# A change to a kernel

A Trainium2 kernel in Tile. Each change is traced through the code before it is run; then its result is given, and at the end why.

## The inputs

From the reference program:

~~~python
kernel_name = 'mk_seq_postln_d4_jaxref_r4_6b13e6'
~~~

The reference program's inputs, by name, type and shape:

~~~text
L0_attn_x: float32 [2, 1024, 1024]
L0_attn_Wqk_w: float32 [256, 1024]
L0_attn_Wqk_b: float32 [256]
L0_attn_Wv_w: float32 [128, 1024]
L0_attn_Wv_b: float32 [128]
L0_attn_Wo_w: float32 [1024, 128]
L0_attn_Wo_b: float32 [1024]
L0_ffn_up: float32 [16, 64, 256]
L0_ffn_down: float32 [16, 256, 64]
L0_ffn_perm: int32 [1024]
L1_attn_conv_w: float32 [3, 1024, 768]
L1_attn_conv_b: float32 [768]
L1_attn_wq: float32 [256, 16, 64]
L1_attn_bq: float32 [16, 64]
L1_attn_wk: float32 [256, 16, 64]
L1_attn_bk: float32 [16, 64]
L1_attn_wv: float32 [256, 16, 64]
L1_attn_bv: float32 [16, 64]
L1_attn_wo: float32 [16, 64, 256]
L1_attn_bo: float32 [256]
L1_attn_proj_w: float32 [256, 1024]
L1_attn_proj_b: float32 [1024]
L1_ffn_weight: float32 [1024, 1024]
L1_ffn_bias: float32 [1024]
L1_ffn_gate_w: float32 [8, 1024]
L1_ffn_in_channel_scale: float32 [8, 1024]
L1_ffn_out_channel_scale: float32 [8, 1024]
L2_attn_in_proj_w: float32 [1024, 4096]
L2_attn_conv_w: float32 [2048, 4]
L2_attn_conv_b: float32 [2048]
L2_attn_x_proj_w: float32 [96, 2048]
L2_attn_dt_proj_w: float32 [2048, 64]
L2_attn_dt_bias: float32 [2048]
L2_attn_A_log: float32 [2048, 16]
L2_attn_D_param: float32 [2048]
L2_attn_out_proj_w: float32 [1024, 2048]
L2_attn_dt_ln_w: float32 [64]
L2_attn_B_ln_w: float32 [16]
L2_attn_C_ln_w: float32 [16]
L2_ffn_w_packed: int32 [1024, 512]
L2_ffn_w_scales: float32 [1024, 8]
L2_ffn_perm: int32 [1024]
L2_ffn_bias: float32 [1024]
L3_attn_Wqkv: float32 [1024, 768]
L3_attn_bqkv: float32 [768]
L3_attn_Wo: float32 [256, 1024]
L3_attn_bo: float32 [1024]
L3_ffn_base_W: float32 [1024, 1024]
L3_ffn_base_b: float32 [1024]
L3_ffn_router_W: float32 [15, 1024]
L3_ffn_router_b: float32 [15]
L3_ffn_A: float32 [8, 16, 1024]
L3_ffn_B: float32 [8, 1024, 16]
L3_ffn_expert_map: int32 [15]
~~~

## The kernel

This version passes the check below. Parts that the changes do not touch are left out, as marked.

~~~python
import math
from contextlib import ExitStack
import concourse.bass as bass
import concourse.tile as tile
from concourse import mybir
from concourse.masks import make_identity
F = mybir.dt.float32
I = mybir.dt.int32
R = mybir.dt.float32r
AF = mybir.ActivationFunctionType
ALU = mybir.AluOpType
AX = mybir.AxisListType
PSUM = bass.MemoryType.PSUM
DRAM = bass.MemoryType.DRAM
P = 128
B = 2
S = 1024
D = 1024
NT = S // P
KD = D // P
HALF = 512
WB = 8
class Net:
    def __init__(self, ctx, tc, ins, out):
# ... lines 25 to 27 left out
        self.wp = ctx.enter_context(tc.tile_pool(name="wp", bufs=WB))
        self.bp = ctx.enter_context(tc.tile_pool(name="bp", bufs=2))
        self.sp = ctx.enter_context(tc.tile_pool(name="sp", bufs=3))
        self.pp = ctx.enter_context(tc.tile_pool(name="pp", bufs=8, space=PSUM))
        self.dp = ctx.enter_context(tc.tile_pool(name="dp", bufs=1, space=DRAM))
# ... lines 33 to 39 left out
        self.ident = c.tile([P, P], F, name="ident")
# ... lines 41 to 43 left out
        self.one = c.tile([P, 1], F, name="one")
# ... lines 45 to 47 left out
    def nm(self, s):
        self.count += 1
        return f"{s}_{self.count}"
    def ps(self):
        return self.pp.tile([P, HALF], F, tag="ps", name=self.nm("ps"))
    def small(self, shape, tag, dtype=F):
        return self.sp.tile(shape, dtype, tag=tag, name=self.nm(tag))
    def w(self, src=None, rows=P):
        t = self.wp.tile([P, 1024], F, tag="w", name=self.nm("w"))
        if src is not None:
            n = src.shape[-1]
            self.nc.sync.dma_start(t[:rows, :n], src)
        return t
    def param(self, pool, name, shape, dtype=F):
        t = pool.tile(shape, dtype, name=self.nm(name))
        self.nc.sync.dma_start(t, self.i[name])
        return t
    def row(self, name):
        t = self.bp.tile([P, D], F, tag="row", name=self.nm("row"))
        self.nc.sync.dma_start(t, self.i[name].partition_broadcast(P))
        return t
    def evac(self, out, in_):
        self.evacs += 1
        if self.evacs % 2:
            self.nc.vector.tensor_copy(out, in_)
        else:
            self.nc.scalar.copy(out, in_)
    def mm(self, out, pairs):
        n = len(pairs)
        for j, (lhsT, rhs) in enumerate(pairs):
            self.nc.tensor.matmul(out, lhsT, rhs, start=j == 0, stop=j == n - 1)
    def xcols(self, k, t0, n):
        return self.xT[:, k, 1 + t0 : 1 + t0 + n]
    def load_x(self, b):
        for tt in range(NT):
            self.nc.sync.dma_start(self.x[:, tt, :], self.i["x"][b, tt * P : (tt + 1) * P, :])
            self.to_xT(tt)
    def to_xT(self, tt):
        nc = self.nc
        for g in range(2):
            p = self.ps()
            for j in range(4):
                k = 4 * g + j
                nc.tensor.transpose(p[:, j * P : (j + 1) * P], self.x[:, tt, k * P : (k + 1) * P], self.ident)
            self.evac(
                self.xT[:, 4 * g : 4 * g + 4, 1 + tt * P : 1 + (tt + 1) * P],
                p.rearrange("p (k t) -> p k t", k=4),
            )
    def add_row(self, row):
        for tt in range(NT):
            self.nc.gpsimd.tensor_tensor(self.x[:, tt, :], self.x[:, tt, :], row, ALU.add)
    def add_x(self, tt, half, p):
        xs = self.x[:, tt, half * HALF : (half + 1) * HALF]
        self.nc.vector.tensor_tensor(xs, xs, p, ALU.add)
    def ln(self, tt):
        self.ln_stats(tt)
        self.ln_roots([tt])
        self.ln_scale(tt)
    def ln_stats(self, tt):
        nc = self.nc
        st = self.small([P, 2, 6], "st")
        for h in range(2):
            nc.vector.bn_stats(st[:, h, :], self.x[:, tt, h * HALF : (h + 1) * HALF])
        nc.vector.bn_aggr(self.mv[:, tt, :], st.rearrange("p a b -> p (a b)"))
    def ln_roots(self, tts):
        nc = self.nc
        v, y = [t[:, tts[0] : tts[-1] + 1, 1] for t in (self.mv, self.rs)]
        nc.vector.tensor_scalar(v, v, 1e-5, None, ALU.add)
        self.rsqrt(y, v)
# ... lines 117 to 120 left out
        nc.scalar.activation(y, y, AF.Exp, scale=-0.5)
# ... lines 122 to 126 left out
    def ln_scale(self, tt):
        self.nc.vector.tensor_scalar(
            self.x[:, tt, :], self.x[:, tt, :], self.mv[:, tt, 0:1], self.rs[:, tt, 1:2], ALU.subtract, ALU.mult
        )
    def table(self):
        self.nc.scalar.preload_act_table_set("natural_log_exp_and_others")
    def softmax_rows(self, t, shape, tag):
        nc = self.nc
        p, a, n = shape
        m = self.small([p, a], tag + "m")
        nc.vector.tensor_reduce(m, t, AX.X, ALU.max)
        nc.vector.tensor_tensor(t, t, m.unsqueeze(2).to_broadcast(shape), ALU.subtract)
        nc.scalar.activation(t, t, AF.Exp)
        s = self.small([p, a], tag + "s")
        nc.vector.tensor_reduce(s, t, AX.X, ALU.add)
        r = self.small([p, a], tag + "r")
        nc.vector.reciprocal(r, s)
        nc.vector.tensor_tensor(t, t, r.unsqueeze(2).to_broadcast(shape), ALU.mult)
    def l0(self, b):
        nc, i = self.nc, self.i
        wqkv = [self.w(i["l0_wqkv"][j]) for j in range(3)]
        wo = self.w(i["l0_wo"])
        row = self.row("l0_bo")
# ... lines 150 to 152 left out
        xd, yd = [[self.dp.tile([D, HALF], F, name=self.nm(n)) for _ in range(2)] for n in ("xd", "yd")]
        with self.tc.tile_pool(name=self.nm("l0a"), bufs=1) as lp, self.tc.tile_pool(name=self.nm("l0b"), bufs=2) as tp:
# ... lines 155 to 194 left out
                def scores(g, qt, kh):
                    pss = [self.ps() for _ in range(4)]
                    for j in range(4):
                        r = slice(32 * j, 32 * j + 32)
                        nc.tensor.matmul(
                            pss[j], qT[g][th][r, qt * P : (qt + 1) * P], kT[g][kh][r, :], start=True, stop=True
                        )
                    return pss
# ... lines 203 to 220 left out
            def attend(th, extra):
                steps = [(g, kt) for g in range(2) for kt in range(NT)]
                pss, pts, po = {}, {}, {}
                def scores(n):
                    g, kt = steps[n]
                    pss[n] = [self.ps() for _ in range(4)]
                    for j in range(4):
                        r = slice(32 * j, 32 * j + 32)
                        nc.tensor.matmul(
                            pss[n][j], kT[g][kt // 4][r, kt % 4 * P : (kt % 4 + 1) * P], qT[g][th][r, :],
                            start=True, stop=True,
                        )
                def exps(n):
                    pts[n] = quad("pt")
                    for j, p in enumerate(pss.pop(n)):
                        nc.scalar.activation(pts[n][:, j, :], p, AF.Exp)
# ... lines 237 to 247 left out
                    oT = tp.tile([P, HALF], F, tag="oT", name=self.nm("oT"))
# ... lines 249 to 255 left out
                    on = tp.tile([P, 16, 16], F, tag="on", name=self.nm("on"))
# ... lines 257 to 264 left out
                N = len(steps)
# ... lines 266 to 368 left out
            def at(extra, n, f):
                extra.setdefault(n, []).append(f)
# ... lines 371 to 394 left out
    def l1_attn(self, b):
        nc, i = self.nc, self.i
        row = self.row("l1_projb")
        self.add_row(row)
        with self.tc.tile_pool(name=self.nm("l1a"), bufs=1) as lp, self.tc.tile_pool(name=self.nm("l1s"), bufs=2) as spool:
# ... lines 400 to 412 left out
            bv = self.row("l1_bv")
            qkv = lp.tile([P, 6, S], F, name=self.nm("qkv"))
            def conv(th, co, wt=None):
                w = {}
                def load():
                    w["w"] = [self.w(i["l1_conv"][co, tap]) for tap in range(3)]
                def call(tap, k):
# ... lines 420 to 431 left out
            for co in range(6):
                load, calls = conv(0, co)
# ... lines 434 to 439 left out
            kh = lp.tile([P, 8, HALF], F, name=self.nm("kh"))
            vh = lp.tile([P, 4, D], F, name=self.nm("vh"))
            def heads(th, ws):
                ts = slice(th * HALF, (th + 1) * HALF)
# ... lines 444 to 451 left out
                for tt in range(4):
                    for nh in range(2):
                        ns = slice(nh * HALF, (nh + 1) * HALF)
                        p = self.ps()
                        t0 = th * HALF + tt * P
                        self.mm(p, [(qkv[:, 4 + k, t0 : t0 + P], ws[4 + k][:, ns]) for k in range(2)])
                        nc.vector.tensor_tensor(vh[:, tt, ns], p, bv[:, ns], ALU.add)
            def attend(calls, per):
                units = [(tt, g) for tt in range(4) for g in range(2)]
                sc, st, pts = {}, {}, {}
                calls = list(calls)
                def other(n):
# ... lines 464 to 466 left out
                def scores(n):
# ... lines 468 to 481 left out
                def exps(n):
# ... lines 483 to 490 left out
                    for par in range(2):
                        s = spool.tile([P, 4, P], F, tag="s", bufs=4, name=self.nm("s"))
                        sm = self.small([P, 4], "l1s")
                        for j in range(4):
                            nc.scalar.activation(
                                s[:, j, :], sc[n][par][:, j * P : (j + 1) * P], AF.Exp, bias=nms[par][:, j : j + 1],
                                accum_out=sm[:, j : j + 1],
# ... lines 498 to 500 left out
                def weights(n, par):
                    s, sm = st[n][par]
# ... lines 503 to 505 left out
                def turn(n):
                    pts[n] = []
                    for s, _ in st.pop(n):
                        p = self.ps()
                        for j in range(4):
                            nc.tensor.transpose(p[:, j * P : (j + 1) * P], s[:, j, :], self.ident)
                        pt = spool.tile([P, HALF], F, tag="pt", bufs=4, name=self.nm("pt"))
                        nc.vector.tensor_copy(pt, p)
                        pts[n].append(pt)
# ... lines 515 to 529 left out
                N = len(units)
# ... lines 531 to 549 left out
            def join(th, wt):
# ... lines 551 to 575 left out
            def norm(tt):
                self.ln_scale(tt)
            def line(th, wt):
                calls = []
# ... lines 580 to 591 left out
            with self.tc.manual_schedule():
# ... lines 593 to 596 left out
                calls = []
# ... lines 598 to 601 left out
                wo = loads("l1_wo")
# ... lines 603 to 607 left out
                wo = loads("l1_wo")
# ... lines 609 to 612 left out
    def l1_ffn(self, b):
        nc, i = self.nc, self.i
        row = self.row("l1_fb")
        self.add_row(row)
        with self.tc.tile_pool(name=self.nm("l1f"), bufs=1) as lp, self.tc.tile_pool(name=self.nm("l1t"), bufs=2) as tp:
# ... lines 618 to 625 left out
            def route(th):
                p = self.ps()
                self.mm(p[:8, :], [(gate[:, k, :], self.xcols(k, th * HALF, HALF)) for k in range(KD)])
                lT = tp.tile([8, HALF], F, tag="lT", name=self.nm("lT"))
# ... lines 630 to 640 left out
            def scale_in(tt):
                hi, lo = parts[tt] = [tp.tile([P, KD, P], R, tag=t, name=self.nm(t)) for t in ("hi", "lo")]
                for g in range(2):
# ... lines 644 to 651 left out
                    xs = self.xT[:, ks, 1 + tt * P : 1 + (tt + 1) * P]
# ... lines 653 to 696 left out
    def l2_attn(self, b):
        nc, i = self.nc, self.i
        NCH, N, NR = 16, 16, 64
        NF = NR + 2 * N
        SL = 8 * NCH
        with (
            self.tc.tile_pool(name=self.nm("l2a"), bufs=1) as lp,
            self.tc.tile_pool(name=self.nm("l2q"), bufs=3) as qp,
            self.tc.tile_pool(name=self.nm("l2t"), bufs=2) as tp,
        ):
# ... lines 707 to 718 left out
            wd = [self.w(i["l2_dtw"][j], NR) for j in range(2)]
            w = self.w(i["l2_rep"])
            rep = lp.tile([P, 8, P], R, name=self.nm("rep"))
            nc.scalar.copy(rep.rearrange("p g n -> p (g n)"), w)
            hist = lp.tile([P, NCH, 3], F, name=self.nm("hist"))
            nc.gpsimd.memset(hist, 0.0)
            hst = lp.tile([P, NCH * N], F, name=self.nm("hst"))
            def tmp(tag, bufs=2, n=HALF):
                return tp.tile([P, n], F, tag=tag, bufs=bufs, name=self.nm(tag))
            def dram(tag, shape, dtype=F):
                return [[self.dp.tile(shape, dtype, name=self.nm(tag)) for _ in range(NCH)] for _ in range(2)]
# ... lines 730 to 735 stand in the diff
                late.setdefault(k, []).append((f, args))
            def l2_x(u, c, p):
                xp = tmp("xp", n=HALF + 3)
                nc.scalar.copy(xp[:, 0:3], hist[:, c, :])
                nc.scalar.copy(xp[:, 3:], p)
                nc.scalar.copy(hist[:, c, :], xp[:, HALF:])
                nc.scalar.activation(p, xp[:, 0:HALF], AF.Identity, scale=cw[:, c, 0:1], bias=cb[:, c : c + 1])
                return xp
# ... lines 744 to 755 stand in the diff
                    px[u] = self.ps()
                nc.tensor.matmul(
                    px[u][:NF, :], wx[:, c * NF : (c + 1) * NF], acc, start=c == 0, stop=c == NCH - 1
# ... lines 759 to 776 stand in the diff
                        p[:, tt * NF : (tt + 1) * NF], raw[:NF, tt * P : (tt + 1) * P], self.ident[:NF, :NF]
                    )
                pn = tmp("pn", 1, 4 * NF)
                nc.scalar.activation(pn, p[:, : 4 * NF], AF.Square)
                ss = self.small([P, 4, 3], "ss")
                parts = ((0, NR), (NR, N), (NR + N, N))
                pnv, pv = [t.rearrange("p (t f) -> p t f", f=NF) for t in (pn, p[:, : 4 * NF])]
                for j, (lo, n) in enumerate(parts):
                    nc.vector.tensor_reduce(ss[:, :, j], pnv[:, :, lo : lo + n], AX.X, ALU.add)
                nc.vector.tensor_scalar(ss[:, :, 0:1], ss[:, :, 0:1], 1.0 / NR, 1e-6, ALU.mult, ALU.add)
                nc.vector.tensor_scalar(ss[:, :, 1:3], ss[:, :, 1:3], 1.0 / N, 1e-6, ALU.mult, ALU.add)
                rr = self.small([P, 4, 3], "rr")
                self.rsqrt(rr, ss)
                for tt in range(4):
                    for j, (lo, n) in enumerate(parts):
                        nc.vector.scalar_tensor_tensor(
# ... lines 793 to 798 stand in the diff
                dbc = tp.tile([NF, HALF], F, tag="dbc", bufs=2, name=self.nm("dbc"))
                nc.scalar.copy(dbc, pT[:NF, :])
                bcd = self.dp.tile([2 * N, HALF], F, name=self.nm("bcd"))
                nc.sync.dma_start(bcd[:], dbc[NR:NF, :])
                br, cr = tmp("br"), tmp("cr", 1)
                for t, r0 in ((br, 0), (cr, N)):
                    nc.sync.dma_start(t, bcd[r0 : r0 + N, :].unsqueeze(1).to_broadcast([N, 8, HALF]))
                norms[u] = [dbc, br, cr, None]
            def l2_cr(u):
                norms[u][3] = self.ps()
                nc.scalar.copy(norms[u][3], norms[u][2])
            def l2_dt(u, c, k):
# ... lines 811 to 816 left out
                e, one, lg = tmp("e", 1), tmp("one", 1), tmp("lg", 1)
# ... lines 818 to 842 left out
                def load():
                    t = qp.tile([P, 2, HALF], F, tag="hl", bufs=2, name=self.nm("hl"))
                    for s in range(2):
                        nc.sync.dma_start(
                            t[64 * s : 64 * s + 64], hld[u][c][:, s, :].rearrange("(a r) t -> r a t", a=2)
                        )
                    hl[u, c] = t
# ... lines 850 to 854 left out
            def rows(k):
# ... lines 856 to 887 left out
            def states(k):
                u, c, q, _ = of(k)
# ... lines 890 to 896 left out
            def y_in(k):
                u, c = k // SL, k % SL // 8
                xc, sz = tmp("xs", 1), tmp("zs", 1)
                nc.sync.dma_start(xc, xcd[u][c][:])
                nc.sync.dma_start(sz, szd[u][c][:])
                return xc, sz
            def y_out(k, xc, sz):
                u, c = k // SL, k % SL // 8
                p = py.pop((u, c))
# ... lines 906 to 944 stand in the diff
                    wt = self.w(i["l2_out"][nh, c2])
                    y = self.w()[:, :HALF].rearrange("p (c t) -> p c t", c=2)
                    for cc in range(2):
                        nc.sync.dma_start(y[:, cc, :], yd[u][2 * c2 + cc][:, pr * 2 * P : (pr + 1) * 2 * P])
                    w["w", nh, pr, c2] = wt, y
                def call(nh, pr, c2, cc, t, now):
                    if c2 == 0 and cc == 0:
                        w[nh, pr, t] = self.ps()
                    p = w[nh, pr, t]
                    wt, y = w["w", nh, pr, c2]
                    last = c2 == NCH // 2 - 1 and cc == 1
                    nc.tensor.matmul(
                        p, y[:, cc, t * P : (t + 1) * P], wt[:, cc * HALF : (cc + 1) * HALF],
                        start=c2 == 0 and cc == 0, stop=last,
                    )
                    if last:
                        at(now + 1, self.add_x, 4 * u + 2 * pr + t, nh, p)
                gap = [(None,)] * 6
                return [
                    (
                        lambda v=(nh, pr, c2): load(*v),
                        gap * (c2 == 0) + [(call, nh, pr, c2, cc, t) for cc in range(2) for t in range(2)],
                    )
                    for pr in range(2) for nh in range(2) for c2 in range(NCH // 2)
# ... lines 969 to 995 stand in the diff
                            ahead.pop(0)[1]()
                        if taken < len(todo):
                            batch.append(todo[taken])
                            taken += 1
                    def pe(last=False):
                        while batch and (last or len(batch) > n - 1):
                            f, *args = batch.pop(0)
                            if f:
                                f(*args, k)
                    live = 0 <= k < 2 * SL
                    if 0 <= k + 6 < 2 * SL:
# ... lines 1007 to 1012 left out
                    for m in range(2):
# ... lines 1014 to 1019 left out
                        if k % 2 == 1 and 0 <= k - 2 < 2 * SL:
                            states(k - 2)
                        for f, args in late.pop(k, []):
                            f(*args)
                        pe(True)
                    if 0 <= k - 1 < 2 * SL:
                        times_c(k - 1)
                    if live and k % 8 == 4:
                        v = y_in(k)
                        at(k + 5, lambda k=k, v=v: y_out(k, *v))
# ... lines 1030 to 1065 stand in the diff
            self.wq = self.dp.tile([D, D], F, name=self.nm("wq"))
        idx = self.small([P, 2], "idx", I)
        nc.sync.dma_start(idx, i["l2_perm"][:, c, :])
        sc = self.w()
        for g in range(2):
            nc.sync.dma_start(sc[64 * g : 64 * g + 64, :], i["l2_scales"][2 * c + g].partition_broadcast(64))
        pk = self.w().bitcast(I)
        nc.sync.dma_start(pk, i["l2_packed"][c * P : (c + 1) * P, :])
        for s in range(2):
# ... lines 1075 to 1078 left out
            else:
                nc.vector.tensor_scalar(q, pk, 4, 15, ALU.logical_shift_right, ALU.bitwise_and)
            nc.vector.scalar_tensor_tensor(f, q, 8.0, sc, ALU.subtract, ALU.mult)
            nc.gpsimd.indirect_dma_start(
                out=self.wq[:],
                out_offset=bass.IndirectOffsetOnAxis(ap=idx[:, s : s + 1], axis=0),
# ... lines 1085 to 1183 stand in the diff
            mp = self.param(lp, "l3_map", [NR, 1], I)
            mf = lp.tile([NR, 1], F, name=self.nm("mf"))
            nc.vector.tensor_copy(mf, mp)
            ei = lp.tile([NR, 8, 16], I, name=self.nm("ei"))
            nc.gpsimd.iota(ei, pattern=[[1, 8], [0, 16]], base=0, channel_multiplier=0)
            oh = lp.tile([NR, P], F, name=self.nm("oh"))
            nc.vector.tensor_copy(oh, ei.rearrange("p a b -> p (a b)"))
            nc.vector.tensor_scalar(oh, oh, mf, None, ALU.is_equal)
            before = lp.tile([P, NR, NR], F, name=self.nm("before"))
            nc.gpsimd.memset(before, 1.0)
            nc.gpsimd.affine_select(
# ... lines 1195 to 1243 stand in the diff
                    self.mm(
                        p,
                        [(self.xcols(k, tt * P, P), wt[k][:, ns]) for k in range(KD)]
# ... lines 1247 to 1254 stand in the diff
        for b in range(B):
            net.load_x(b)
# ... lines 1257 to 1266 stand in the diff
    def rows(w, per):
        k, n = w.shape
        return c(w.reshape(k // (per * P), per, P, n).transpose(0, 2, 1, 3).reshape(-1, P, per * n))
    def cols(v):
        return c(v.reshape(-1, P).T)
    o = {"x": c(g("L0_attn_x"))}
    w = g("L0_attn_Wqk_w").reshape(P, 2, D)
    bias = g("L0_attn_Wqk_b").reshape(P, 2)
    w = [w[:, 0], w[:, 1], g("L0_attn_Wv_w")]
    o["l0_wqkv"] = np.concatenate([rows(t.T, 8) for t in w])
# ... lines 1277 to 1331 left out
def kernel(**inputs):
# ... lines 1333 to 1337 left out
    ins = {
# ... lines 1339 to 1346 left out
~~~

## The check

Each version is built for the chip and then run in the instruction-level simulator with its race detector on. The run must end, and the outputs must be finite and agree with the reference within bounds. A version can fail by a data race, a semaphore race, a deadlock, NaN or inf, wrong values, a read of memory that it has not written, or a refusal by the build. The simulator fills memory that was never written with NaN and refuses most reads of bytes that still belong to an earlier tile. Tile gives a tile its slot at its first write; tiles of one tag take their slots in the order in which the code first writes them, while other ready work may be reordered; a deadlock over slots is found when the kernel is built.

## Change 1, to the kernel above

~~~diff
--- before.py
+++ after.py
@@ -730,6 +730,7 @@
             xcd, szd, yd = [dram(t, [P, HALF]) for t in ("xcd", "szd", "yd")]
             dxd = dram("dxd", [32, 4, HALF])
             hld = dram("hld", [P, 2, HALF])
+            ZB = 3
             px, norms, hl, hs, dA, py = {}, {}, {}, {}, {}, {}
             late = {}
             def at(k, f, *args):
@@ -744,12 +745,10 @@
             def l2_taps(c, p, xp):
                 for k in range(1, 4):
                     nc.vector.scalar_tensor_tensor(p, xp[:, k : k + HALF], cw[:, c, k : k + 1], p, ALU.mult, ALU.add)
-            def l2_silu(u, c, p, zo):
+            def l2_silu(u, c, p):
                 acc = tmp("xo")
                 nc.scalar.activation(acc, p, AF.Silu)
-                nc.scalar.activation(zo, zo, AF.Silu)
                 nc.sync.dma_start(xcd[u][c][:], acc)
-                nc.sync.dma_start(szd[u][c][:], zo)
                 return acc
             def l2_px(u, c, acc):
                 if c == 0:
@@ -759,18 +758,15 @@
                 )
             def l2_in(u, c):
                 u0 = u * HALF
-                pz, p = self.ps(), self.ps()
-                for t, m in ((pz, 16), (p, 0)):
-                    w = self.w(i["l2_in"][m + c])
-                    self.mm(t, [(w[:, k * P : (k + 1) * P], self.xcols(k, u0, HALF)) for k in range(KD)])
+                p = self.ps()
+                w = self.w(i["l2_in"][c])
+                self.mm(p, [(w[:, k * P : (k + 1) * P], self.xcols(k, u0, HALF)) for k in range(KD)])
                 xp = l2_x(u, c, p)
-                zo = tmp("zo")
-                nc.scalar.copy(zo, pz)
                 l2_taps(c, p, xp)
-                l2_px(u, c, l2_silu(u, c, p, zo))
+                l2_px(u, c, l2_silu(u, c, p))
             def l2_norm(u):
                 raw = tmp("xo")
-                nc.scalar.copy(raw[:NF, :], px[u][:NF, :])
+                nc.scalar.copy(raw[:NF, :], px.pop(u)[:NF, :])
                 p = self.ps()
                 for tt in range(4):
                     nc.tensor.transpose(
@@ -793,6 +789,8 @@
                             pnv[:, tt, lo : lo + n], pv[:, tt, lo : lo + n], rr[:, tt, j : j + 1],
                             lnw[:, lo : lo + n], ALU.mult, ALU.mult,
                         )
+                return pnv
+            def l2_spread(u, pnv):
                 pT = self.ps()
                 for tt in range(4):
                     nc.tensor.transpose(pT[:NF, tt * P : (tt + 1) * P], pnv[:, tt, :], self.ident)
@@ -906,39 +904,61 @@
                 nc.vector.scalar_tensor_tensor(p, xc, dpar[:, c : c + 1], p, ALU.mult, ALU.add)
                 nc.vector.tensor_tensor(sz, sz, p, ALU.mult)
                 nc.sync.dma_start(yd[u][c][:], sz)
-            def ins(u, k0):
+            def ins(u):
                 def one(u, c):
                     u0 = u * HALF
                     w = {}
                     def load():
-                        for m in (16, 0):
-                            w[m] = self.w(i["l2_in"][m + c])
-                    def call(m, k, now):
+                        w["w"] = self.w(i["l2_in"][c])
+                    def call(k, now):
                         if k == 0:
-                            w[m, 0] = self.ps()
-                        p = w[m, 0]
+                            w["p"] = self.ps()
+                        p = w["p"]
                         nc.tensor.matmul(
-                            p, w[m][:, k * P : (k + 1) * P], self.xcols(k, u0, HALF), start=k == 0, stop=k == KD - 1
+                            p, w["w"][:, k * P : (k + 1) * P], self.xcols(k, u0, HALF), start=k == 0, stop=k == KD - 1
                         )
-                        if k == KD - 1 and m:
-                            def z():
-                                w["z"] = tmp("zo")
-                                nc.scalar.copy(w["z"], p)
-                            at(now + 1, z)
-                        elif k == KD - 1:
+                        if k == KD - 1:
                             def x():
                                 w["x"] = l2_x(u, c, p)
                             at(now + 1, x)
                             at(now + 2, lambda: l2_taps(c, p, w["x"]))
                             def s():
-                                w["s"] = l2_silu(u, c, p, w["z"])
-                                nc.scalar.preload_act_table_set("natural_log_exp_and_others")
+                                w["s"] = l2_silu(u, c, p)
+                                self.table()
                             at(now + 3, s)
                             at(now + 5, lambda: l2_px(u, c, w["s"]))
                             if c == NCH - 1:
-                                at(now + 6, l2_norm, u)
-                    return load, [(call, m, k) for m in (16, 0) for k in range(KD)]
+                                at(now + 6, lambda: at(now + 8, l2_spread, u, l2_norm(u)))
+                    return load, [(call, k) for k in range(KD)]
                 return [one(u, c) for c in range(NCH)]
+            def gates(u):
+                zs = []
+                def one(c):
+                    w = {}
+                    def load():
+                        w["w"] = self.w(i["l2_in"][16 + c])
+                    def call(k, now):
+                        if k == 0:
+                            w["p"] = self.ps()
+                        p = w["p"]
+                        nc.tensor.matmul(
+                            p, w["w"][:, k * P : (k + 1) * P], self.xcols(k, u * HALF, HALF), start=k == 0, stop=k == KD - 1
+                        )
+                        if k == KD - 1:
+                            def z():
+                                zs.append((c, tmp("zo", ZB)))
+                                nc.scalar.copy(zs[-1][1], p)
+                            at(now + 1, z)
+                            if c % 2:
+                                def silu():
+                                    for cc, zo in zs:
+                                        nc.scalar.activation(zo, zo, AF.Silu)
+                                        nc.sync.dma_start(szd[u][cc][:], zo)
+                                    zs.clear()
+                                    self.table()
+                                at(now + 2, silu)
+                    return load, [(call, k) for k in range(KD)]
+                return [one(c) for c in range(NCH)]
             def outs(u):
                 w = {}
                 def load(nh, pr, c2):
@@ -969,27 +989,26 @@
                 ]
             for c in range(NCH):
                 l2_in(0, c)
-            BEFORE = 16
+            BEFORE = 23
             with self.tc.manual_schedule():
-                fill = []
-                for n, (load, calls) in enumerate(ins(1, 0)):
-                    fill.append((load, calls))
                 todo, ahead = [], []
                 def take(units, lead):
                     for n, (load, calls) in enumerate(units):
                         ahead.append((len(todo) - lead, load))
                         todo.extend(calls)
-                take(fill, 20)
+                take(gates(0), 20)
+                take(ins(1), 20)
+                take(gates(1), 20)
                 taken = 0
-                l2_norm(0)
+                at(-BEFORE, lambda: at(4 - BEFORE, l2_spread, 0, l2_norm(0)))
                 for k in range(-BEFORE, 2 * SL + 6):
-                    if -BEFORE <= k < 2 * SL - 16 and k % 8 == 0:
+                    if -16 <= k < 2 * SL - 16 and k % 8 == 0:
                         l2_dt((k + 16) // SL, (k + 16) % SL // 8, k)
                     if k == SL + 12:
                         take(outs(0), 8)
                     if k == -1 or k == SL:
                         l2_cr(max(k, 0) // SL)
-                    n = 4 if k < -1 else 2
+                    n = 5 if k < -1 else 2 + (k % 4 == 0)
                     batch = []
                     for _ in range(n):
                         while ahead and ahead[0][0] <= taken:
@@ -1030,36 +1049,7 @@
                 while late:
                     for f, args in late.pop(min(late)):
                         f(*args)
-            def tail(u, first):
-                if first:
-                    for tt in range(4):
-                        self.ln(4 * u + tt)
-                        self.to_xT(4 * u + tt)
-                    return
-                for nh in range(2):
-                    acc = [self.ps() for _ in range(4)]
-                    for c2 in range(NCH // 2):
-                        w = self.w(i["l2_out"][nh, c2])
-                        y = self.w()
-                        for cc in range(2):
-                            nc.sync.dma_start(y[:, cc * HALF : (cc + 1) * HALF], yd[u][2 * c2 + cc][:])
-                        for cc in range(2):
-                            c = 2 * c2 + cc
-                            for tt in range(4):
-                                nc.tensor.matmul(
-                                    acc[tt],
-                                    y[:, cc * HALF + tt * P : cc * HALF + (tt + 1) * P],
-                                    w[:, cc * HALF : (cc + 1) * HALF],
-                                    start=c == 0,
-                                    stop=c == NCH - 1,
-                                )
-                    for tt in range(4):
-                        self.add_x(4 * u + tt, nh, acc[tt])
-                for tt in range(4):
-                    self.ln(4 * u + tt)
-                    self.to_xT(4 * u + tt)
-            tail(0, True)
-            tail(1, False)
+        return yd[1]
     def l2_dequant(self, c):
         nc, i = self.nc, self.i
         if c == 0:
@@ -1085,99 +1075,16 @@
                 in_=f,
                 in_offset=None,
             )
-    def l2_ffn(self, b):
-        row = self.row("l2_fb")
-        self.add_row(row)
-        wt = [self.w(self.wq[k * P : (k + 1) * P, :]) for k in range(KD)]
-        for tt in range(NT):
-            for nh in range(2):
-                p = self.ps()
-                self.mm(p, [(self.xcols(k, tt * P, P), wt[k][:, nh * HALF : (nh + 1) * HALF]) for k in range(KD)])
-                self.add_x(tt, nh, p)
-            self.ln(tt)
-            self.to_xT(tt)
-    def l3_attn(self, b):
+    def late(self, b, yd):
         nc, i = self.nc, self.i
-        row = self.row("l3_bo")
-        self.add_row(row)
-        wt = [self.w(i["l3_wqkv"][k]) for k in range(KD)]
+        NCH, NR = 16, 15
+        rows = {"l2_fb": self.row("l2_fb"), "l3_bo": self.row("l3_bo")}
         with self.tc.tile_pool(name=self.nm("l3a"), bufs=1) as lp, self.tc.tile_pool(name=self.nm("l3p"), bufs=2) as tp:
             bqk = self.param(lp, "l3_bqk", [P, 4])
             bv = lp.tile([P, 256], F, name=self.nm("bv"))
             nc.sync.dma_start(bv, i["l3_bv"].partition_broadcast(P))
             qk = lp.tile([P, 4, S], F, name=self.nm("qk"))
             v = lp.tile([P, NT, 256], F, name=self.nm("v"))
-            for th in range(2):
-                for m in range(4):
-                    p = self.ps()
-                    self.mm(
-                        p, [(wt[k][:, m * P : (m + 1) * P], self.xcols(k, th * HALF, HALF)) for k in range(KD)]
-                    )
-                    nc.scalar.activation(
-                        qk[:, m, th * HALF : (th + 1) * HALF], p, AF.Identity, bias=bqk[:, m : m + 1]
-                    )
-            for tt in range(NT):
-                p = self.ps()
-                self.mm(p[:, :256], [(self.xcols(k, tt * P, P), wt[k][:, 512:768]) for k in range(KD)])
-                nc.vector.tensor_tensor(v[:, tt, :], p[:, :256], bv, ALU.add)
-            wo = [self.w(i["l3_wo"][k]) for k in range(2)]
-            for th in range(2):
-                pt = lp.tile([P, NT, HALF], F, tag="pt", bufs=2, name=self.nm("pt"))
-                rinv = lp.tile([P, 4], F, tag="rinv", bufs=2, name=self.nm("rinv"))
-                for q in range(4):
-                    t0 = (4 * th + q) * P
-                    mx = self.small([P, 2], "l3mx")
-                    pss = []
-                    for kh in range(2):
-                        p = self.ps()
-                        self.mm(
-                            p,
-                            [(qk[:, m, t0 : t0 + P], qk[:, 2 + m, kh * HALF : (kh + 1) * HALF]) for m in range(2)],
-                        )
-                        nc.vector.tensor_reduce(mx[:, kh : kh + 1], p, AX.X, ALU.max)
-                        pss.append(p)
-                    nm = self.small([P, 1], "l3nm")
-                    nc.vector.tensor_reduce(nm, mx, AX.X, ALU.max, negate=True)
-                    nc.vector.tensor_scalar(nm, nm, 1.0 / 16.0, None, ALU.mult)
-                    pr = tp.tile([P, S], F, tag="pr", name=self.nm("pr"))
-                    for kh in range(2):
-                        nc.scalar.activation(
-                            pr[:, kh * HALF : (kh + 1) * HALF], pss[kh], AF.Exp, bias=nm, scale=1.0 / 16.0
-                        )
-                    sm = self.small([P, 1], "l3sm")
-                    nc.vector.tensor_reduce(sm, pr, AX.X, ALU.add)
-                    nc.vector.reciprocal(rinv[:, q : q + 1], sm)
-                    for g in range(2):
-                        p = self.ps()
-                        for j in range(4):
-                            kt = 4 * g + j
-                            nc.tensor.transpose(p[:, j * P : (j + 1) * P], pr[:, kt * P : (kt + 1) * P], self.ident)
-                        self.evac(
-                            pt[:, 4 * g : 4 * g + 4, q * P : (q + 1) * P], p.rearrange("p (k t) -> p k t", k=4)
-                        )
-                oT = tp.tile([P, 2, HALF], F, tag="oT", bufs=1, name=self.nm("oT"))
-                for m in range(2):
-                    p = self.ps()
-                    self.mm(p, [(v[:, kt, m * P : (m + 1) * P], pt[:, kt, :]) for kt in range(NT)])
-                    self.evac(oT[:, m, :], p)
-                for q in range(4):
-                    tt = 4 * th + q
-                    for nh in range(2):
-                        p = self.ps()
-                        self.mm(
-                            p,
-                            [(oT[:, m, q * P : (q + 1) * P], wo[m][:, nh * HALF : (nh + 1) * HALF]) for m in range(2)],
-                        )
-                        xs = self.x[:, tt, nh * HALF : (nh + 1) * HALF]
-                        nc.vector.scalar_tensor_tensor(xs, p, rinv[:, q : q + 1], xs, ALU.mult, ALU.add)
-                    self.ln(tt)
-                    self.to_xT(tt)
-    def l3_ffn(self, b):
-        nc, i = self.nc, self.i
-        NR = 15
-        row = self.row("l3_fb")
-        self.add_row(row)
-        with self.tc.tile_pool(name=self.nm("l3f"), bufs=1) as lp:
             rw = self.param(lp, "l3_rw", [P, KD, NR])
             rb = lp.tile([P, NR], F, name=self.nm("rb"))
             nc.sync.dma_start(rb, i["l3_rb"].partition_broadcast(P))
@@ -1195,49 +1102,162 @@
                 out=before, in_=before, compare_op=ALU.is_gt, fill=0.0, base=0,
                 pattern=[[1, NR], [-1, NR]], channel_multiplier=0,
             )
-            p = self.ps()
-            for tt in range(NT):
-                self.mm(p[:, tt * NR : (tt + 1) * NR], [(self.xcols(k, tt * P, P), rw[:, k, :]) for k in range(KD)])
-            pr = lp.tile([P, NT, NR], F, name=self.nm("pr"))
-            nc.vector.tensor_tensor(
-                pr,
-                p[:, : NT * NR].rearrange("p (t n) -> p t n", n=NR),
-                rb.unsqueeze(1).to_broadcast([P, NT, NR]),
-                ALU.add,
-            )
-            self.softmax_rows(pr, [P, NT, NR], "l3f")
-            sh = [P, NT, NR, NR]
-            other = pr.unsqueeze(2).to_broadcast(sh)
-            own = pr.unsqueeze(3).to_broadcast(sh)
-            gt = lp.tile(sh, F, name=self.nm("gt"))
-            eq = lp.tile(sh, F, name=self.nm("eq"))
-            for tt in range(NT):
-                nc.vector.tensor_tensor(gt[:, tt], other[:, tt], own[:, tt], ALU.is_gt)
-                nc.vector.tensor_tensor(eq[:, tt], other[:, tt], own[:, tt], ALU.is_equal)
-                nc.vector.tensor_tensor(eq[:, tt], eq[:, tt], before, ALU.mult)
-                nc.vector.tensor_tensor(gt[:, tt], gt[:, tt], eq[:, tt], ALU.add)
-            rank = lp.tile([P, NT, NR], F, name=self.nm("rank"))
-            nc.vector.tensor_reduce(rank, gt, AX.X, ALU.add)
-            nc.vector.scalar_tensor_tensor(pr, rank, 7.5, pr, ALU.is_lt, ALU.mult)
             prT = lp.tile([NR, S], F, name=self.nm("prT"))
-            for th in range(2):
+            hT = lp.tile([P, S], F, name=self.nm("hT"))
+            wb = self.param(lp, "l3_B", [P, D])
+            def stats(tt):
+                self.ln_stats(tt)
+                self.ln_roots([tt])
+            def norm(tt, row=None):
+                self.ln_scale(tt)
+                self.to_xT(tt)
+                if row is not None:
+                    nc.gpsimd.tensor_tensor(self.x[:, tt, :], self.x[:, tt, :], row, ALU.add)
+            def out_proj():
+                for nh in range(2):
+                    acc = [self.ps() for _ in range(4)]
+                    for c2 in range(NCH // 2):
+                        w = self.w(i["l2_out"][nh, c2])
+                        y = self.w()
+                        for cc in range(2):
+                            nc.sync.dma_start(y[:, cc * HALF : (cc + 1) * HALF], yd[2 * c2 + cc][:])
+                        for cc in range(2):
+                            c = 2 * c2 + cc
+                            for tt in range(4):
+                                nc.tensor.matmul(
+                                    acc[tt],
+                                    y[:, cc * HALF + tt * P : cc * HALF + (tt + 1) * P],
+                                    w[:, cc * HALF : (cc + 1) * HALF],
+                                    start=c == 0,
+                                    stop=c == NCH - 1,
+                                )
+                        if nh == 0 and c2 % 2 == 1:
+                            norm(c2 // 2, rows["l2_fb"])
+                    for tt in range(4):
+                        self.add_x(4 + tt, nh, acc[tt])
+            def ffn2(wt, tt):
+                for nh in range(2):
+                    p = self.ps()
+                    self.mm(p, [(self.xcols(k, tt * P, P), wt[k][:, nh * HALF : (nh + 1) * HALF]) for k in range(KD)])
+                    self.add_x(tt, nh, p)
+                stats(tt)
+            def heads(wt, th):
+                for m in range(4):
+                    p = self.ps()
+                    self.mm(
+                        p, [(wt[k][:, m * P : (m + 1) * P], self.xcols(k, th * HALF, HALF)) for k in range(KD)]
+                    )
+                    nc.scalar.activation(
+                        qk[:, m, th * HALF : (th + 1) * HALF], p, AF.Identity, bias=bqk[:, m : m + 1]
+                    )
+            def values(wt, tt):
+                p = self.ps()
+                self.mm(p[:, :256], [(self.xcols(k, tt * P, P), wt[k][:, 512:768]) for k in range(KD)])
+                nc.vector.tensor_tensor(v[:, tt, :], p[:, :256], bv, ALU.add)
+            pts, rinv, prs, oTs, sc = {}, {}, {}, {}, {}
+            def scores(tt):
+                sc[tt] = []
+                for kh in range(2):
+                    p = self.ps()
+                    self.mm(
+                        p,
+                        [(qk[:, m, tt * P : (tt + 1) * P], qk[:, 2 + m, kh * HALF : (kh + 1) * HALF]) for m in range(2)],
+                    )
+                    sc[tt].append(p)
+            def exps(tt):
+                th, q = tt // 4, tt % 4
+                if q == 0:
+                    pts[th] = lp.tile([P, NT, HALF], F, tag="pt", bufs=2, name=self.nm("pt"))
+                    rinv[th] = lp.tile([P, 4], F, tag="rinv", bufs=2, name=self.nm("rinv"))
+                mx = self.small([P, 2], "l3mx")
+                for kh in range(2):
+                    nc.vector.tensor_reduce(mx[:, kh : kh + 1], sc[tt][kh], AX.X, ALU.max)
+                nm = self.small([P, 1], "l3nm")
+                nc.vector.tensor_reduce(nm, mx, AX.X, ALU.max, negate=True)
+                nc.vector.tensor_scalar(nm, nm, 1.0 / 16.0, None, ALU.mult)
+                pr = tp.tile([P, S], F, tag="pr", name=self.nm("pr"))
+                sm = self.small([P, 2], "l3sm")
+                for kh in range(2):
+                    nc.scalar.activation(
+                        pr[:, kh * HALF : (kh + 1) * HALF], sc[tt][kh], AF.Exp, bias=nm, scale=1.0 / 16.0,
+                        accum_out=sm[:, kh : kh + 1],
+                    )
+                del sc[tt]
+                prs[tt] = pr, sm
+            def turn(tt):
+                th, q = tt // 4, tt % 4
+                pr, sm = prs.pop(tt)
+                for g in range(2):
+                    p = self.ps()
+                    for j in range(4):
+                        kt = 4 * g + j
+                        nc.tensor.transpose(p[:, j * P : (j + 1) * P], pr[:, kt * P : (kt + 1) * P], self.ident)
+                    self.evac(
+                        pts[th][:, 4 * g : 4 * g + 4, q * P : (q + 1) * P], p.rearrange("p (k t) -> p k t", k=4)
+                    )
+                r = rinv[th][:, q : q + 1]
+                nc.vector.tensor_tensor(r, sm[:, 0:1], sm[:, 1:2], ALU.add)
+                nc.vector.reciprocal(r, r)
+            def mix(th):
+                oTs[th] = tp.tile([P, 2, HALF], F, tag="oT", bufs=1, name=self.nm("oT"))
+                for m in range(2):
+                    p = self.ps()
+                    self.mm(p, [(v[:, kt, m * P : (m + 1) * P], pts[th][:, kt, :]) for kt in range(NT)])
+                    self.evac(oTs[th][:, m, :], p)
+            def join(wo, tt):
+                th, q = tt // 4, tt % 4
+                for nh in range(2):
+                    p = self.ps()
+                    self.mm(
+                        p,
+                        [(oTs[th][:, m, q * P : (q + 1) * P], wo[m][:, nh * HALF : (nh + 1) * HALF]) for m in range(2)],
+                    )
+                    xs = self.x[:, tt, nh * HALF : (nh + 1) * HALF]
+                    nc.vector.scalar_tensor_tensor(xs, p, rinv[th][:, q : q + 1], xs, ALU.mult, ALU.add)
+                stats(tt)
+            st = {}
+            def route(th):
+                p = self.ps()
+                self.mm(p[:NR, :], [(rw[:, k, :], self.xcols(k, th * HALF, HALF)) for k in range(KD)])
+                lT = tp.tile([NR, HALF], F, tag="lT", bufs=1, name=self.nm("lT"))
+                nc.scalar.copy(lT, p[:NR, :])
                 p = self.ps()
                 for j in range(4):
-                    nc.tensor.transpose(p[:NR, j * P : (j + 1) * P], pr[:, 4 * th + j, :], self.ident)
-                nc.vector.tensor_copy(prT[:, th * HALF : (th + 1) * HALF], p[:NR, :])
-            wa = self.w(i["l3_A"])
-            hT = lp.tile([P, S], F, name=self.nm("hT"))
-            for th in range(2):
+                    nc.tensor.transpose(p[:, j * NR : (j + 1) * NR], lT[:, j * P : (j + 1) * P], self.ident[:NR, :NR])
+                sh = [P, 4, NR]
+                pr = tp.tile(sh, F, tag="rpr", name=self.nm("rpr"))
+                nc.vector.tensor_tensor(
+                    pr, p[:, : 4 * NR].rearrange("p (t n) -> p t n", n=NR), rb.unsqueeze(1).to_broadcast(sh), ALU.add
+                )
+                self.softmax_rows(pr, sh, "l3f")
+                st[th] = pr
+            def rank(th, j):
+                pr = st[th][:, j]
+                sh = [P, NR, NR]
+                other = pr.unsqueeze(1).to_broadcast(sh)
+                own = pr.unsqueeze(2).to_broadcast(sh)
+                gt = tp.tile(sh, F, tag="gt", name=self.nm("gt"))
+                eq = tp.tile(sh, F, tag="eq", name=self.nm("eq"))
+                nc.vector.tensor_tensor(gt, other, own, ALU.is_gt)
+                nc.vector.tensor_tensor(eq, other, own, ALU.is_equal)
+                nc.vector.tensor_tensor(eq, eq, before, ALU.mult)
+                nc.vector.tensor_tensor(gt, gt, eq, ALU.add)
+                rk = self.small([P, NR], "rank")
+                nc.vector.tensor_reduce(rk, gt, AX.X, ALU.add)
+                nc.vector.scalar_tensor_tensor(pr, rk, 7.5, pr, ALU.is_lt, ALU.mult)
+            def experts(wa, th):
                 ts = slice(th * HALF, (th + 1) * HALF)
+                p = self.ps()
+                for j in range(4):
+                    nc.tensor.transpose(p[:NR, j * P : (j + 1) * P], st[th][:, j, :], self.ident)
+                nc.vector.tensor_copy(prT[:, ts], p[:NR, :])
                 p = self.ps()
                 self.mm(p, [(wa[:, k * P : (k + 1) * P], self.xcols(k, th * HALF, HALF)) for k in range(KD)])
                 nc.scalar.mul(hT[:, ts], p, 2.0)
                 p = self.ps()
                 nc.tensor.matmul(p, oh, prT[:, ts], start=True, stop=True)
                 nc.vector.tensor_tensor(hT[:, ts], hT[:, ts], p, ALU.mult)
-            wt = [self.w(i["l3_fw"][k]) for k in range(KD)]
-            wb = self.param(lp, "l3_B", [P, D])
-            for tt in range(NT):
+            def ffn3(wt, tt):
                 for nh in range(2):
                     ns = slice(nh * HALF, (nh + 1) * HALF)
                     p = self.ps()
@@ -1247,8 +1267,72 @@
                         + [(hT[:, tt * P : (tt + 1) * P], wb[:, ns])],
                     )
                     self.add_x(tt, nh, p)
-                self.ln(tt)
+                stats(tt)
+            def done(tt):
+                self.ln_scale(tt)
                 nc.sync.dma_start(self.out[b, tt * P : (tt + 1) * P, :], self.x[:, tt, :])
+            with self.tc.manual_schedule():
+                for tt in range(4):
+                    stats(tt)
+                out_proj()
+                for tt in range(4, 8):
+                    stats(tt)
+                wt = [self.w(self.wq[k * P : (k + 1) * P, :]) for k in range(KD)]
+                for n in range(NT):
+                    ffn2(wt, n)
+                    if n < 4:
+                        norm(4 + n, rows["l2_fb"])
+                    if n >= 1:
+                        norm(n - 1, rows["l3_bo"])
+                wt = [self.w(i["l3_wqkv"][k]) for k in range(KD)]
+                heads(wt, 0)
+                norm(7, rows["l3_bo"])
+                for tt in range(4):
+                    values(wt, tt)
+                heads(wt, 1)
+                for tt in range(4, 8):
+                    values(wt, tt)
+                row = self.row("l3_fb")
+                wo = [self.w(i["l3_wo"][k]) for k in range(2)]
+                wa = lp.tile([P, D], F, name=self.nm("wa"))
+                nc.sync.dma_start(wa, i["l3_A"])
+                wt = [self.w(i["l3_fw"][k]) for k in range(6)]
+                scores(0)
+                for n in range(1, NT + 1):
+                    exps(n - 1)
+                    if n < NT:
+                        scores(n)
+                    if n == 5:
+                        mix(0)
+                    if n >= 6:
+                        join(wo, n - 6)
+                    turn(n - 1)
+                    if n >= 7:
+                        norm(n - 7, row)
+                join(wo, 3)
+                norm(2, row)
+                mix(1)
+                norm(3, row)
+                route(0)
+                for n in range(4):
+                    join(wo, 4 + n)
+                    rank(0, n)
+                    if n >= 1:
+                        norm(4 + n - 1, row)
+                wt += [self.w(i["l3_fw"][k]) for k in range(6, KD)]
+                experts(wa, 0)
+                ffn3(wt, 0)
+                norm(7, row)
+                route(1)
+                for n in range(1, NT):
+                    if n == 4:
+                        experts(wa, 1)
+                    ffn3(wt, n)
+                    if n < 3:
+                        rank(1, 2 * n - 2)
+                        rank(1, 2 * n - 1)
+                    done(n - 1)
+                done(NT - 1)
 def net_kernel(tc, ins, out):
     with ExitStack() as ctx:
         net = Net(ctx, tc, ins, out)
@@ -1257,10 +1341,7 @@
             net.l0(b)
             net.l1_attn(b)
             net.l1_ffn(b)
-            net.l2_attn(b)
-            net.l2_ffn(b)
-            net.l3_attn(b)
-            net.l3_ffn(b)
+            net.late(b, net.l2_attn(b))
 def layouts(g):
     import numpy as np
     c = np.ascontiguousarray
~~~

### Trace

1. Hunks in order.
- `ZB = 3`: depth of tag "zo", used through `tmp`, 2 KiB per slot.
- `l2_silu` loses `zo` and its store to `szd`; `l2_in` loses the gate matmul and one PSUM tile.
- `l2_norm` uses `px.pop(u)` and now ends with `return pnv`; `l2_spread(u, pnv)` takes the second half.
- `ins(u)` keeps only the x half; the new `gates(u)` makes "zo" tiles and stores them to `szd`.
- Driver: `BEFORE = 23`, n of 5 and 2 or 3, todo = gates(0), ins(1), gates(1); norm and spread of u=0 go through `late`.
- `tail` goes; `return yd[1]`.
- `l2_ffn`, `l3_attn`, `l3_ffn` become one `late(b, yd)` with pools l3a and l3p under `manual_schedule`, tags "ps", "w", "row", "pt", "rinv", "pr", "oT", "lT", "rpr", "gt", "eq".
- `net_kernel` calls `net.late(b, net.l2_attn(b))`.

2. Is u=0 normalised before use? `at(-BEFORE, lambda: at(4 - BEFORE, l2_spread, 0, l2_norm(0)))` runs the norm at k=-23 and spreads at k=-19. `for f, args in late.pop(k, [])` stands in the loop body without a test on k. The first `l2_dt` is now limited by `-16 <= k`, so it comes at k=-16, three steps after `norms[0]` is set. `l2_cr(0)` comes at k=-1.

3. Call rate. Steps -23 to -2 are 22 steps of 5, giving 110 calls; k=-1 brings 112. Then k=0 gives 115, k=4 gives 124, k=6 gives 128: gates(0) ends near k=6. At 9 calls per four steps, ins(1) ends near k=63 and gates(1) near k=120. `y_in` reads `szd[0][0]` at k=4, stored in the prelude, and `szd[0][15]` at k=124, stored near k=8. `szd[1][0]` is read at k=132, stored near k=72; `szd[1][15]` is stored near k=122 and read at k=252. Every store is emitted before its load, and these are Tile's DRAM tiles, so the dependence is recorded.

4. u=1: the last ins call near k=63 puts the norm near 69 and the spread near 71. `l2_dt` asks for u=1 first at k=112. The inner lambda evaluates `l2_norm(u)` at now+6 and schedules now+8, a later key, so it is not lost. `cr` has one slot; its u=0 tile was last read by `l2_cr(0)` at k=-1. `br` and `dbc` have two slots each. `pn` has one, and the u=0 spread is long past.

5. Can `zs` mix pairs, or "zo" run out? Let an odd channel finish at step b: z at b+1, silu at b+2. With five calls a step, the next even channel can finish at b+1, with z at b+2. That z is appended during step b+1, the silu during step b, so silu stands first in the list and `zs.clear()` precedes the append. At most two tiles are pending; three slots cover them. `w` and `p` are local to each channel and call, so no late closure reads a successor's tile.

6. PSUM in the l2 loop: `px[1]` and the cr copy are long lived, as before. An ins tile lives about 6.5 steps and one starts every 3.56, so two overlap. No new long-lived bank appears. `raw` takes "xo" at now+6, after `l2_px` at now+5 read the last `acc`.

7. "w" slots: one load per eight calls at a lead of 20 keeps about four in flight, the same density as two per sixteen. l2 also gains 2 KiB from ZB; its total cannot be formed from the printed lines.

8. out_proj: `acc` holds four of the eight "ps" slots. `norm` at c2=1,3,5,7 takes two each time, eight tiles in all. Would the ninth "ps" tile wait on `acc`, which frees only at the later `add_x`? Allocation is from the free pool, not a fixed rotation, and each norm's tiles are freed by an evac already emitted; four slots serve them. `px` living across many later `self.ps()` calls rests on the same point.

9. ffn2 order. norm(0..3) write xT 0..3 and add l2_fb before the loop. n=0: ffn2(0), norm(4). n=1: ffn2(1), norm(5), norm(0, l3_bo). n=3: norm(7), norm(2). n=4: ffn2(4), norm(3). n=7: ffn2(7), norm(6). `heads(wt, 0)` needs columns 0 to 511, already written; norm(7) precedes heads(1). Each xT tile is rewritten after its ffn2 read. stats(4..7) precede norm(4..7). The residual gets the row only after `to_xT`, matching the old `add_row` order.

10. Rows: two slots. l2_fb is last used at n=3, and the l3_fb load is written after that, so its slot frees. "w": eight for wq, eight for wqkv, then two wo plus six fw fill eight. Do the last two fw tiles wait on something later? They follow join(7), the last reader of `wo`, and `wa` now lives in `lp`, so no slot cycle forms.

11. Attention: turn(3) is at n=4, mix(0) at n=5, joins 0..2 at n=6..8, join(3) after. `oT` has one slot, and mix(1) follows join(3). turn(7) at n=8 fills the last part of `pts[1]` before mix(1). `pr` and `sm` are made and consumed within one n. `exps` releases its score banks before the next `scores`. `rinv` is written in turn(tt) before join(tt). `sm[:, kh]` gets both accumulator outputs before the add.

12. Routing: lhsT [128,15] with rhs [128,512] gives `p[:15]`; `lT` [15,128] with `ident[:15,:15]` transposes to [128,15]. route(0) follows norm(3). rank(0,0..3) precede experts(0). route(1) follows norm(7); rank(1,0..3) fall at n=1 and 2, and experts(1) at n=4 before ffn3(4). `other` and `own` broadcast as before, one axis fewer, so the tie mask `before` keeps its sense. done(n-1) follows stats(n-1).

13. Space in late, bytes per partition: lp is qk 16384, v 8192, bv 1024, four 4096 tiles, pt 32768, small ones about 2.7 KiB: near 77.4 KB. tp: pr 8192, oT 4096, lT 2048, gt/eq 3712, rpr 512: 18.6 KB. Outside, wp 32768, bp 8192, with x and xT about 65.6 KB if sized as indexed. About 203 KB against about 212,800; small tags are partly unseen, but several KiB remain.

14. Operands: GpSimd adds x and row, both in SBUF; PSUM readers are VectorE and ScalarE. The new VectorE two-input ops all start at partition 0. The Trainium skill's PSUM page bars GpSimd from PSUM, and nothing here breaks that.

15. Weighing: no fault was found. The riskiest new access is `szd` read by `y_in` now that the gates run late; the counts of step 3 with `take(gates(0), 20)` placed first close it. The remaining risk is unseen SBUF totals and slot pressure. The forecast is a pass.

Verdict before the run: it passes the check (chance of passing: 77 in 100).

### Result

The version passed the check.

## Why change 1 passed

A near version deadlocked:

~~~text
DeadlockException: Deadlock detected!
Tile row_3855_16379 (needed by I-16380, InstDMACopy from kernel.py::67) is waiting for a slot of tag 'row' of pool 'bp' (bufs=2); all of that tag's slots are held by row_3011_13031, row_3241_14196.
Tile w_3161_13668 (needed by I-13669, InstDMACopy from kernel.py::59) is waiting for a slot of tag 'w' of pool 'wp' (bufs=8); all of that tag's slots are held by w_3014_13037, w_3015_13039, w_3016_13041, w_3017_13043, w_3018_13045, w_3019_13047, w_3159_13664, w_3160_13666.
If the tiles on a line above must be live at the same time, raise bufs= for their tag or give some of them another tag.
  line 1423, in kernel: with tile.TileContext(nc) as tc:
~~~

From that version to this one:

~~~diff
--- before.py
+++ after.py
@@ -1295,6 +1295,7 @@
                 row = self.row("l3_fb")
                 wo = [self.w(i["l3_wo"][k]) for k in range(2)]
-                wa = self.w(i["l3_A"])
-                wt = [self.w(i["l3_fw"][k]) for k in range(5)]
+                wa = lp.tile([P, D], F, name=self.nm("wa"))
+                nc.sync.dma_start(wa, i["l3_A"])
+                wt = [self.w(i["l3_fw"][k]) for k in range(6)]
                 scores(0)
                 for n in range(1, NT + 1):
@@ -1319,5 +1320,5 @@
                     if n >= 1:
                         norm(4 + n - 1, row)
-                wt += [self.w(i["l3_fw"][k]) for k in range(5, KD)]
+                wt += [self.w(i["l3_fw"][k]) for k in range(6, KD)]
                 experts(wa, 0)
                 ffn3(wt, 0)
~~~

The riskiest place is the eight slots of tag "w" (`WB = 8`) in the last part of `late`. ffn3(0) reads all eight `l3_fw` tiles, and they stay live until the last ffn3. `experts(wa, 1)` runs only at `n == 4`, after ffn3(0) to ffn3(3).

The line that keeps it right is `wa = lp.tile([P, D], F, name=self.nm("wa"))`. Two wo tiles and six fw tiles fill the eight slots, and the last two fw tiles take the wo slots after join(7).

The near version had `wa = self.w(i["l3_A"])` and five early fw tiles. Nine tiles then had to be live together. By the naming order, w_3014 is wa, w_3015 to w_3019 are the five early fw, and w_3159 and w_3160 are two of the later three. w_3161, the last fw, waits for wa's slot, while wa's last reader stands behind ffn3(0), which needs w_3161.

The row line is likely a consequence: row_3011 fits the `l3_fb` row, still due in `norm(7, row)` after ffn3(0).

The deciding rule, that tiles of one tag share its `bufs` slots, comes from the message. In the kernel before the change, wa's readers all preceded the ffn loop, so its slot could free.

On a chip. No chip run of this version is shown, and a pass in the simulator leaves that open.

The trace in hindsight. The forecast was right. Step 10 decided it: "two wo plus six fw fill eight", the last two fw following join(7), with `wa` in `lp`, is exactly the count that the near version broke. Step 15 named `szd` as the riskiest access; the near run points to the "w" slots instead, which step 10 had closed. The result settles the doubts left open in steps 7, 13 and 15 about SBUF space and slot pressure, and the late-closure order of step 5. Steps 7 and 13 rested partly on left-out lines, since the small tags and the l2 total are not all printed.

To carry over. When phases are interleaved so that a weight tile's last read moves behind work that needs a whole set of weights, count the tiles of that tag live at once, up to each one's last reader, against `bufs`.
